# A change to a kernel

A Trainium2 kernel in raw Bass. Each change is traced through the code before it is run; then its result is given, and at the end why.

## The inputs

From the reference program:

~~~python
kernel_name = 'mk_gnn_preln_d4_gnn_r8_f8f24a'
~~~

The reference program's inputs, by name, type and shape:

~~~text
x: float32 [6250, 64]
src: int32 [206250]
dst: int32 [206250]
edge_attr_5: float32 [206250, 5]
edge_attr_64: float32 [206250, 64]
edge_weight: float32 [206250]
L0_gnn_W1: float32 [64, 64]
L0_gnn_b1: float32 [64]
L0_gnn_W2: float32 [64, 64]
L0_gnn_b2: float32 [64]
L0_gnn_W3: float32 [64, 64]
L0_gnn_b3: float32 [64]
L1_gnn_W1: float32 [64, 64]
L1_gnn_b1: float32 [64]
L1_gnn_W2: float32 [64, 64]
L1_gnn_b2: float32 [64]
L2_gnn_Wh: float32 [64, 64]
L2_gnn_bh: float32 [64]
L2_gnn_Wm: float32 [64, 64]
L2_gnn_bm: float32 [64]
L2_gnn_We: float32 [192, 64]
L2_gnn_be: float32 [64]
L2_gnn_Wl: float32 [64, 64]
L2_gnn_r1_W1: float32 [64, 64]
L2_gnn_r1_b1: float32 [64]
L2_gnn_r1_W2: float32 [64, 64]
L2_gnn_r1_b2: float32 [64]
L2_gnn_r2_W1: float32 [64, 64]
L2_gnn_r2_b1: float32 [64]
L2_gnn_r2_W2: float32 [64, 64]
L2_gnn_r2_b2: float32 [64]
L2_gnn_r3_W1: float32 [64, 64]
L2_gnn_r3_b1: float32 [64]
L2_gnn_r3_W2: float32 [64, 64]
L2_gnn_r3_b2: float32 [64]
L3_gnn_W_lin: float32 [64, 128]
L3_gnn_b_lin: float32 [128]
L3_gnn_W_edge: float32 [5, 128]
L3_gnn_b_edge: float32 [128]
L3_gnn_att: float32 [1, 2, 128]
L3_gnn_bias: float32 [64]
~~~

## The kernel

This version passes the check below. Parts that the changes do not touch are left out, as marked.

~~~python
from contextlib import ExitStack
import concourse.bass as bass
from concourse import mybir
F32 = mybir.dt.float32
BF16 = mybir.dt.bfloat16
F16 = mybir.dt.float16
I32 = mybir.dt.int32
ALU = mybir.AluOpType
ACT = mybir.ActivationFunctionType
AX = mybir.AxisListType
P = 128
D = 64
N = 6250
E = 206250
NH = -(-N // P)
NP = NH * P
LAST = N - (NH - 1) * P
U = 8
BC = 96
NB = -(-E // (P * BC))
CE = NB * BC
EP = CE * P
EI = CE // (2 * U)
PAIR = 2 * P
TMAX = (E + NH * (PAIR - 1)) // P
TT = -(-TMAX // (4 * U)) * 4 * U
TI = TT // (2 * U)
TX = TT + 2 * U
SLOTS = TT * P
PAD_LO = 200.0
S5 = 8
E1, L1 = 10, 10 + D
RW = 10 + 2 * D
NG = TT // U
OFF = 4
LAG = 8
MASK = -1e25
RD = 2
NB5 = 5
HEADS = 2
LN_EPS = 1e-5
SLOPE = 0.2
BIG = 1e30
CH = 4
CHUNKS = [(c, min(CH, NH - c)) for c in range(0, NH, CH)]
NCH = len(CHUNKS)
LH = D + NB5 + 1
LA = HEADS * LH
HW = HEADS * D + HEADS
KA = D + 1 + NB5
TQ = TT // 4
PAIRS = U // 2
HI_BITS = 6
assert NG % 8 == 0 and NH <= 1 << HI_BITS and PAIRS * HI_BITS <= 24 and TQ <= 512
PW = HEADS * D + 2 * HEADS
TAIL = HEADS * (NB5 + 1)
MS, ND = 256, 512
NBS, NBD = -(-NP // MS), -(-NP // ND)
SD = 16
NBLK = NBS * SD + SD - 2
BLK = MS // P * ND
PAD_NODE = 6400
W = 8
TRIO = 3 * W
TRIOS = CE // TRIO
BATCHES = CE // W
GROUPS = CE // U
BITS = 32
THR = float(BITS - 2)
LATER = 1.0 / 64
G_PUT = 42
PUT_LOOPS = TRIOS // 4
HALF = 8
H_LOOP = 4 * TRIO // 4
H_REST = GROUPS - HALF * H_LOOP
assert CE % (4 * TRIO) == 0 and N <= PAD_NODE < 1 << 13 and PAD_NODE // P >= NH and PAD_NODE // MS == NBS
assert PUT_LOOPS == 2 * HALF + 1 and 0 <= H_REST < GROUPS
PART = 5
FULL = NBD - 1
TAILS = [(0, 0, 13), (0, 13, 12), (1, 0, 13), (1, 13, 11)]
PARTS = FULL * PART + len(TAILS)
LASTSUB = (NP - FULL * ND) // P
DUOS = FULL // 2
# ... lines 84 to 86 left out
EV_PQ, EV_ATT, EV_TAIL = 5, 7, 8
class Chain:
    def __init__(self, eng, sem):
        self.eng, self.sem, self.n, self.base = eng, sem, 0, None
    def __call__(self, ins):
        ins.then_inc(self.sem, 1)
        self.n += 1
        self.eng.wait_ge(self.sem, self.n if self.base is None else self.base + self.n)
def build(nc, a, out):
    ctx = ExitStack()
    with ctx:
        def sb(name, shape, dt=F32):
            return ctx.enter_context(nc.sbuf_tensor(name, shape, dt))
        def sem(name):
            return ctx.enter_context(nc.semaphore(name))
        adj = nc.dram_tensor("adj", (NBLK, P, BLK), F32).ap()
        rec_src = nc.dram_tensor("rec_src", (SLOTS, RW), F32).ap()
        q_table = [nc.dram_tensor(f"q_table{k}", (NP, D), F32).ap() for k in range(2)]
        lo_row = nc.dram_tensor("lo_row", (TT, P), BF16).ap()
        h_table = nc.dram_tensor("h_table", (NP, HW), F32).ap()
        b_row = nc.dram_tensor("b_row", (4, 2 * U * P), F32).ap()
        pen_row = nc.dram_tensor("pen_row", (1, NG * 10), F32).ap()
        w5_rows = nc.dram_tensor("w5_rows", (HEADS, NB5), F32).ap()
# ... lines 110 to 132 left out
        FT = [arena[0:D, n * NP:(n + 1) * NP] for n in range(3)]
# ... lines 134 to 144 left out
        gat8 = [arena[:, aend + n * U * HW:aend + (n + 1) * U * HW].rearrange("p (u w) -> p u w", u=U) for n in range(8)]
# ... lines 146 to 183 left out
        excess, own, first, elsewhere, trash = [dup_i[:, n] for n in range(5)]
# ... lines 185 to 196 left out
        ring_i = sb("ring_i", [P, 8, U], I32)
# ... lines 198 to 223 left out
        gat4 = [gat_flat[:, n * U * D:(n + 1) * U * D].rearrange("p (u d) -> p u d", u=U) for n in range(4)]
# ... lines 225 to 245 left out
        same = [ctx.enter_context(nc.psum_tensor(f"same{n}", [P, W * P], F32)) for n in range(2)]
        bank = [same[n // 2][:, n % 2 * 512:(n % 2 + 1) * 512] for n in range(4)]
        bank += [ctx.enter_context(nc.psum_tensor(f"bank{n}", [P, 512], F32)) for n in range(4, 8)]
        w_conv = [sb(f"w_conv{k}", [2 * D, D]) for k in range(5)]
        b_conv = [sb(f"b_conv{k}", [2 * D, 1]) for k in range(5)]
        CONVS = ["L0_gnn_W1", "L0_gnn_W2", "L0_gnn_W3", "L1_gnn_W1", "L1_gnn_W2"]
        MLPS = ["h", "r1_1", "r1_2", "m", "r2_1", "r2_2", "r3_1", "r3_2"]
# ... lines 253 to 308 left out
        v_oh = sem("v_oh")
        a_far = sem("a_far")
        a_oh = sem("a_oh")
        p_hist = sem("p_hist")
        p_hist_end = sem("p_hist_end")
        v_hist = sem("v_hist")
        dve_ln = sem("dve_ln")
        act_ln = sem("act_ln")
        v_h = sem("v_h")
        n_tr = sem("n_tr")
        n_cp = sem("n_cp")
        n_mm = sem("n_mm")
        n_ev = sem("n_ev")
        d_table = sem("d_table")
        f_mm = sem("f_mm")
        f_act = sem("f_act")
        f_res = sem("f_res")
        v_ones = sem("v_ones")
        p_pre = sem("p_pre")
        a_pre = sem("a_pre")
        p_lot = sem("p_lot")
        a_lot = sem("a_lot")
        d_lo = sem("d_lo")
        l_idx = sem("l_idx")
        l_gat = [sem(f"l_gat{n}") for n in range(4)]
        l_pay = [sem(f"l_pay{n}") for n in range(4)]
        l_lo = [sem(f"l_lo{n}") for n in range(4)]
        l_abs = sem("l_abs")
        l_oht = sem("l_oht")
        l_oh = sem("l_oh")
        l_mm = sem("l_mm")
        l_q1 = sem("l_q1")
        l_z = sem("l_z")
        l_fn = sem("l_fn")
        l_msg = sem("l_msg")
        l_out = sem("l_out")
        l_add = sem("l_add")
        v_wz = sem("v_wz")
        v_w5 = sem("v_w5")
        d_w5 = sem("d_w5")
        v_pen = sem("v_pen")
        d_pen = sem("d_pen")
        t_gat = [sem(f"t_gat{n}") for n in range(8)]
        t_rec = [sem(f"t_rec{n}") for n in range(8)]
        t_lo = [sem(f"t_lo{n}") for n in range(4)]
        t_bb = [sem(f"t_bb{n}") for n in range(2)]
        d_bst = sem("d_bst")
        t_idx = sem("t_idx")
        t_b = sem("t_b")
        t_bt = sem("t_bt")
        t_cb = sem("t_cb")
        t_abs = sem("t_abs")
        t_rel = sem("t_rel")
        t_m = sem("t_m")
        t_ai = sem("t_ai")
        t_nt = sem("t_nt")
        t_mm = sem("t_mm")
        t_s = sem("t_s")
        t_ex = sem("t_ex")
        t_w = sem("t_w")
        t_oh = sem("t_oh")
        t_out = sem("t_out")
        t_add = sem("t_add")
        t_step = sem("t_step")
        d_out = sem("d_out")
        W_LOADS = 4 * len(CONVS) + 2 * len(MLPS) + 15
        def hold(eng, s, value):
            eng.wait_ge(s, value)
            eng.sem_inc(s_passed, 1)
        def live(i, n):
            return not isinstance(i, int) or 0 <= i * 8 + n < NG
        def eights(eng, body):
            for n in range(-8, 8):
                body(0, n)
            with eng.Fori(1, NG // 8 - 1) as i:
                for n in range(8):
                    body(i, n)
            for n in range(8):
                body(NG // 8 - 1, n)
        def nth(i, n, lag=LAG):
            return i * 8 + (n + 1 + lag)
        def buckets(eng, t, i, q, per=2):
            word = eng.value_load(hi_row[t][0:1, bass.ds(i * per + q, 1)], min_val=0, max_val=(1 << 24) - 1)
            return [nc.s_assert_within((word >> (HI_BITS * p)) & ((1 << HI_BITS) - 1), 0, NH - 1,
                                       skip_runtime_bounds_check_because="the chip packed bucket numbers below NH")
                    for p in range(PAIRS)]
        def conv_groups(k, duo, part):
            at = (k * DUOS + duo) * PART + part
            upto = lambda n: G_PUT + n * (GROUPS - G_PUT) // (5 * DUOS * PART)
            return range(upto(at), upto(at + 1))
        block = ctx.enter_context(nc.Block())
        def nodes_rows(t):
            return t.rearrange("(h l) d -> l h d", l=P)
        @block.sync
        def _(sp):
# ... lines 404 to 410 left out
            def load_rows(i, j, r):
                for b in range(3):
                    at = bass.ds(i * (2 * TRIO * P) + (j * TRIO + b * W) * P, W * P)
                    for n in range(2):
                        sp.dma_start(rows_i[r][b * BITS + n * 16:b * BITS + n * 16 + 13, :],
                                     rows_of[n][:, at].to_broadcast([13, W * P])).then_inc(s_rows[r], 16)
# ... lines 417 to 435 left out
            for k in range(5):
# ... lines 437 to 443 left out
                for n, (half, s0, m) in enumerate(TAILS):
                    sp.wait_ge(e_part, k * PARTS + FULL * PART + n + 1)
                    sp.dma_start(tail_ring[n][:, 0:m], by_dst[:, FULL, s0:s0 + m, half * ND:half * ND + P]).then_inc(d_adj[n], 16)
            for q in range(2):
                sp.wait_ge(d_scat[q], EI * 16 * U)
            sp.dma_start(tabs[1][:, 0:TT, :], rec_src.rearrange("(p t) r -> p t r", p=P)[:, :, 0:RD]).then_inc(d_tab, 16)
            def store_table(stage_, table, tile):
                sp.wait_ge(n_ev, NCH * (stage_ + 1))
                sp.dma_start(nodes_rows(table), tile).then_inc(d_table, 16)
            rec = rec_src.rearrange("(p t) r -> p t r", p=P)
            sp.wait_ge(a_lot, 4)
# ... lines 455 to 459 left out
            def load_edges(k, i, n):
                sp.dma_start(pay4[n], rec[:, bass.ds(i * (4 * U) + n * U, U), :]).then_inc(l_pay[n], 16)
                sp.dma_start(lo_bc[n], lo_rows[bass.ds(i * 4 + n, 1), :].to_broadcast([P, U * P])).then_inc(l_lo[n], 16)
            def load_all_edges(k):
                if k:
                    sp.wait_ge(f_res, NCH * 4)
                    sp.wait_ge(l_msg, NG + OFF)
                    sp.wait_ge(l_oht, NG + OFF)
                for n in range(4):
                    load_edges(k, 0, n)
                with sp.Fori(1, NG // 4) as i:
                    for n in range(4):
                        sp.wait_ge(l_msg, i * 4 + (k * NG + n - 3 + OFF))
                        sp.wait_ge(l_oht, i * 4 + (k * NG + n - 3 + OFF))
                        load_edges(k, i, n)
# ... lines 475 to 477 left out
            sp.wait_ge(n_ev, NCH * (EV_ATT + 1))
            sp.dma_start(nodes_rows(h_table), proj[:, :, 0:HW]).then_inc(d_table, 16)
            sp.dma_start(pen10, pen_row.to_broadcast([P, NG * 10])).then_inc(d_pen, 16)
            def scores(i, n):
# ... lines 482 to 502 left out
        def _(pool):
            nc.gpsimd.memset(ident[:], 0.0).then_inc(s_const, 1)
            nc.gpsimd.memset(ones[:], 1.0).then_inc(s_const, 1)
            nc.gpsimd.memset(x[:, NH - 1, :], 0.0).then_inc(s_x0, 1)
            nc.gpsimd.iota(iota_lo[:], [[1, P]], base=0, channel_multiplier=0,
                           allow_small_or_imprecise_dtypes=True).then_inc(s_const, 1)
# ... lines 509 to 512 left out
            nc.gpsimd.iota(dup[:, 4:6].rearrange("p n (b t) -> p n b t", t=W)[:, 1], [[0, 3], [-1, W]], base=W - 1, channel_multiplier=0,
                           allow_small_or_imprecise_dtypes=True).then_inc(s_const, 1)
            nc.gpsimd.iota(trash.rearrange("p (b t) -> p b t", t=W), [[0, 3], [P, W]], base=0, channel_multiplier=1).then_inc(s_const, 1)
            nc.gpsimd.iota(bit_no[:], [[1, 1]], base=0, channel_multiplier=1).then_inc(s_const, 1)
            nc.gpsimd.iota(neg_p[:], [[1, 1]], base=0, channel_multiplier=-1,
                           allow_small_or_imprecise_dtypes=True).then_inc(s_const, 1)
            pool.wait_ge(s_const, 9)
            nc.gpsimd.affine_select(out=ident[:], in_=ident[:], compare_op=ALU.not_equal, fill=1.0,
                                    base=0, pattern=[[-1, P]], channel_multiplier=1).then_inc(s_const, 1)
            nc.gpsimd.affine_select(out=tri[:], in_=ones[:], compare_op=ALU.is_gt, fill=0.0,
                                    base=0, pattern=[[1, P]], channel_multiplier=-1).then_inc(s_const, 1)
            nc.gpsimd.iota(tile_iota, [[1, TT]], base=0, channel_multiplier=0,
                           allow_small_or_imprecise_dtypes=True).then_inc(s_tiles, 1)
            pool.sem_inc(p_put, 12)
            counts = adj.rearrange("c p (x o) -> (c p x) o", o=1)
            def record(q, u):
                nc.gpsimd.indirect_dma_start(
                    rec_src, bass.IndirectOffsetOnAxis(ring_i[:, q, u:u + 1], 0), pay[:, q, u, :], None,
                    bounds_check=SLOTS - 1, oob_is_err=False).then_inc(d_scat[q], 16)
            def group(number, q):
                hold(pool, a_ring, number + 1)
                for u in range(U):
                    record(q, u)
            def batch(i, b, between=True):
# ... lines 537 to 540 left out
                    nc.gpsimd.indirect_dma_start(
                        counts, bass.IndirectOffsetOnAxis(put_at[:, b // 3 % 4, c:c + 1], 0), put_n[:, b // 3 % 4, c:c + 1], None,
                        compute_op=ALU.add).then_inc(d_put, 16)
                if between:
                    if b % 4 == 0:
                        hold(pool, a_ring, i * 6 + (b // 4 - 5))
                    for u in range(b % 4 * 2, b % 4 * 2 + 2):
                        record(b // 4 % 2, u)
                pool.wait_ge(d_put, i * (24 * W * 16) + (b + 1) * W * 16)
                pool.sem_inc(p_put, 1)
            pool.wait_ge(s_blank, 16 * (NBS + 1))
            for b in range(24):
                batch(0, b, between=False)
            pool.wait_ge(s_filled, 16)
            with pool.Fori(1, BATCHES // 24) as i:
                for b in range(24):
                    batch(i, b)
            for b in range(12):
                batch(BATCHES // 24, b, between=False)
            with pool.Fori(G_PUT // 2, GROUPS // 2) as i:
                for q in range(2):
                    group(i * 2 + q, q)
            for q in range(2):
                pool.wait_ge(d_scat[q], EI * 16 * U)
            for k in range(2):
                pool.wait_ge(d_table, 16 * (1 + k))
                with pool.Fori(0, NG // 4) as i:
                    for n in range(4):
                        hold(pool, l_idx, i * 4 + (k * NG + n + 1))
                        for u in range(U):
                            nc.gpsimd.indirect_dma_start(
                                gat4[n][:, u, :], None, q_table[k],
                                bass.IndirectOffsetOnAxis(ring_i[:, n, u:u + 1], 0)).then_inc(l_gat[n], 16)
            pool.wait_ge(d_table, 16 * 3)
            with pool.Fori(0, NG // 8) as i:
                for n in range(8):
                    hold(pool, t_idx, nth(i, n))
                    for u in range(U):
                        nc.gpsimd.indirect_dma_start(
                            gat8[n][:, u, :], None, h_table,
                            bass.IndirectOffsetOnAxis(ring_i[:, n, u:u + 1], 0)).then_inc(t_gat[n], 16)
        @block.scalar
        def _(act):
            def load(dst, src):
                act.dma_start(dst, src).then_inc(s_w, 16)
                loads[0] += 1
            loads = [0]
            row = lambda v: v.rearrange("(o d) -> o d", o=1)
            for k, name in enumerate(CONVS):
                for n in range(2):
                    load(halves(w_conv[k], n), a[name])
                    load(halves(b_conv[k], n), a[name.replace("W", "b")].rearrange("(d o) -> d o", o=1))
            for m in MLPS:
                wn, bn = mlp_name[m]
                load(w_mlp[m][:], a["L2_gnn_" + wn])
                load(b_mlp[m][:], a["L2_gnn_" + bn].rearrange("(d o) -> d o", o=1))
            load(w_pq[:, 0:D], a["L2_gnn_We"][0:D, :])
            load(w_pq[:, D:2 * D], a["L2_gnn_We"][D:2 * D, :])
            act.wait_ge(v_wz, 1)
            load(w_ew[0:D, HEADS:HEADS + D], a["L2_gnn_We"][2 * D:3 * D, :])
            load(w_ew[0:D, HEADS + D:HEADS + 2 * D], a["L2_gnn_Wl"])
            load(w_ew[D:D + 1, HEADS:HEADS + D], row(a["L2_gnn_be"]))
            load(w_ha[:, 0:HEADS * D], a["L3_gnn_W_lin"])
            load(b_ha[:, 0:HEADS * D], row(a["L3_gnn_b_lin"]).to_broadcast([P, HEADS * D]))
            load(hs_flat[:, 0:o5],
# ... lines 606 to 628 left out
            def load_attr(pair, q):
                act.dma_start(attr_in[q][0:D, :], at64[:, bass.ds(pair * (2 * U * P) + q * U * P, U * P)]).then_inc(d_attr[q], 16)
                act.dma_start(attr_in[q][D + 1:KA, :], at5t[:, bass.ds(pair * (2 * U * P) + q * U * P, U * P)]).then_inc(d_attr[q], 16)
                act.dma_start(a5[:, q], at5[:, bass.ds(pair * (2 * U) + q * U, U), :]).then_inc(d_attr[q], 16)
# ... lines 633 to 648 left out
            def next_record(pair, q, more=True):
                hold(act, d_scat[q], pair * (16 * U))
                fill_record(pair, q, more)
            def low_digits(key, column, number, q):
                act.wait_ge(p_hist, number + 1)
                for u in range(U):
                    last = act.activation(bh_lo[:, q, u, :], iota_lo[:], ACT.Abs, bias=lo_f[key][:, bass.ds(column + u, 1)], scale=-1.0)
                last.then_inc(a_far, 1)
                act.wait_ge(a_far, number + 1)
                act.activation(bh_lo[:, q], bh_lo[:, q], ACT.Relu, bias=1.0, scale=-1.0).then_inc(a_oh, 1)
            def digits_of(key, i, first, m):
                low_digits(key, i * (H_LOOP * U) + (first + m) * U, i * H_LOOP + (key * GROUPS + first + m), m % 2)
            def digits_between():
                for n in range(H_REST):
                    low_digits(0, (GROUPS - H_REST + n) * U, GROUPS - H_REST + n, n % 2)
                for n in range(H_REST):
                    low_digits(1, n * U, GROUPS + n, n % 2)
            def fill_start():
                act.wait_ge(s_filled, 16)
                act.wait_ge(v_ones, 1)
                act.sem_inc(a_pre, 2)
                for q in range(2):
                    load_attr(0, q)
            def root(n):
                act.wait_ge(dve_ln, n + 1)
                act.activation(stat[:], stat2[:], ACT.Sqrt).then_inc(act_ln, 1)
            def node_copies(tr, ev, dst, rows):
                for c, (_, n) in enumerate(CHUNKS):
                    act.wait_ge(n_tr, NCH * tr + c + 1)
                    if c >= 2:
                        act.wait_ge(n_mm, NCH * ev + c - 1)
                    act.copy(dst[0:rows, c % 2, 0:n * P], bank[c % 2][0:rows, 0:n * P]).then_inc(n_cp, 1)
            def digits_and_records(key, i, first, fresh=False):
                for m in range(2 * H_LOOP):
                    low_digits(key, i * (2 * H_LOOP * U) + (first + m) * U, i * (2 * H_LOOP) + (key * GROUPS + first + m), m % 2)
                    if m % 8 == 7:
                        g = m // 8
                        if fresh and g < 2:
                            fill_record(0, g)
                        else:
                            next_record(i * 3 + (g // 2 - 3), g % 2)
# ... lines 690 to 703 left out
            def outputs(k):
                fn = ACT.Identity if k in (2, 4) else ACT.Relu
                for n in range(DUOS):
                    for part in range(PART):
                        for g in conv_groups(k, n, part):
                            next_record(g // 2, g % 2, more=g + 2 < GROUPS)
                    act.wait_ge(e_scaled, k * (DUOS + 1) + n + 1)
                    cols = out_t[:, n * ND:(n + 1) * ND]
                    act.activation(cols, cols, fn, bias=b_conv[k][:, 0:1]).then_inc(a_out, 1)
                act.wait_ge(e_scaled, (k + 1) * (DUOS + 1))
                act.activation(out_tail, out_tail, fn, bias=b_conv[k][0:D, 0:1]).then_inc(a_out, 1)
# ... lines 715 to 739 left out
            def layer_act(j, m, dst):
                for c, (c0_, n) in enumerate(CHUNKS):
                    act.wait_ge(f_mm, NCH * j + c + 1)
                    act.activation(dst[:, c0_ * P:(c0_ + n) * P], bank[2 + c % 2][0:D, 0:n * P], ACT.Silu,
                                   bias=b_mlp[m][:, 0:1]).then_inc(f_act, 1)
            def propagate_act(k):
                G = k * NG
                def distance(i, n):
                    act.wait_ge(l_lo[n], i * 16 + (k * (NG // 4) * 16 + 16))
                    act.activation(lo_bc[n], lo_bc[n], ACT.Abs, bias=neg_p[:, 0:1]).then_inc(l_abs, 1)
                def onehot_rows(i, n):
                    act.wait_ge(l_abs, i * 4 + (G + n + 1))
                    act.wait_ge(l_mm, i * 4 + (G + n - 1 + OFF))
                    act.activation(oht[n % 2], lo_bc[n], ACT.Relu, bias=1.0, scale=-1.0).then_inc(l_oht, 1)
                def silu(i, n):
                    act.wait_ge(l_z, i * 4 + (G + n + 1 + OFF))
                    act.wait_ge(l_out, i * 4 + (G + n - 1 + OFF))
                    act.activation(msg[n % 2], gat4[n], ACT.Silu).then_inc(l_fn, 1)
                def group(i, n, left=4):
                    if left > 2:
                        distance(i + (n + 2) // 4, (n + 2) % 4)
                    if left > 1:
                        onehot_rows(i + (n + 1) // 4, (n + 1) % 4)
                    silu(i, n)
# ... lines 764 to 783 left out
            def scores(i, n):
                if live(i, n):
                    act.wait_ge(t_s, nth(i, n))
                    act.activation(score[n % 4], score[n % 4], ACT.Exp).then_inc(t_ex, 1)
                if live(i, n + 2):
                    act.wait_ge(t_bt, nth(i, n + 2))
                    act.wait_ge(d_bst, nth(i, n) * 16)
                    act.copy(b_sb[n % 2], bank[n % 2][0:2 * U, 0:P]).then_inc(t_cb, 1)
                    his = buckets(act, 1, i, n + 2, 8)
                    for b in range(PAIRS):
                        last = act.copy(nt[(n + 2) % 4][:, 0:2, b + 1], ai_tab[:, bass.ds(his[b] * HEADS, HEADS)])
                    last.then_inc(t_ai, 1)
                    act.wait_ge(t_abs, nth(i, n + 2))
                    act.wait_ge(t_mm, nth(i, n))
                    act.activation(oht_l3[n % 2], lo_l3[(n + 2) % 4], ACT.Relu, bias=1.0, scale=-1.0).then_inc(t_rel, 1)
                if live(i, n + 3):
# ... lines 800 to 805 left out
        def _(pe):
# ... lines 807 to 817 left out
            def edge_terms(pair, q):
                pe.wait_ge(d_attr[q], pair * 48 + 48)
                for b in range(4):
                    pe.wait_ge(a_pre, pair * 8 + (q * 4 + b + 1))
                    for j in range(2):
                        at = attr_in[q][:, (2 * b + j) * P:(2 * b + j + 1) * P]
                        last = mm(bank[4 + b % 2][:, j * (RW - S5):(j + 1) * (RW - S5)], at, w_ew[:], start=True, stop=True)
                    last.then_inc(p_pre, 1)
            def hist_group(number, q):
                pe.wait_ge(v_oh, number + 1)
                pe.wait_ge(a_oh, number + 1)
                for u in range(U):
                    last = mm(bank[6][:, 0:NH], bh_lo[:, q, u, :], bh_hi[:, q, u, :], start=False, stop=False)
                last.then_inc(p_hist, 1)
            def hist_begin(key):
                if key:
                    pe.wait_ge(v_hist, key)
                mm(bank[6][:, 0:NH], zero_bf[:, 0:P], zero_bf[:, 0:NH], start=True, stop=False)
            def hist_end(key):
                mm(bank[6][:, 0:NH], zero_bf[:, 0:P], zero_bf[:, 0:NH], start=False, stop=True).then_inc(p_hist_end, 1)
            def transposes(tr, wait_h, src=h, width=D):
                def chunk(c):
                    c0_, n = CHUNKS[c]
                    if c == 0:
                        pe.wait_ge(v_h, wait_h)
                    if c >= 2:
                        pe.wait_ge(n_cp, NCH * tr + c - 1)
                    for j in range(n):
                        last = nc.tensor.transpose(bank[c % 2][0:width, j * P:(j + 1) * P], src[:, c0_ + j, :], ident[:])
                    last.then_inc(n_tr, 1)
                return chunk
# ... lines 849 to 864 left out
            def spread_dinv():
                for c, (c0_, n) in enumerate(CHUNKS):
                    duo, half = c // 2, c % 2
                    if c >= 4 and half == 0:
                        pe.wait_ge(a_dinv, duo - 1 if duo < DUOS else DUOS)
                    b = bank[duo % 2] if duo < DUOS else bank[2]
                    for j in range(n):
                        last = mm(halves(b, half)[:, j * P:(j + 1) * P], dinv[:, c0_ + j:c0_ + j + 1].to_broadcast([P, D]), ident[:],
                                  start=True, stop=True)
                    if half or duo == DUOS:
                        last.then_inc(p_dinv, 1)
            def conv(k):
                for duo in range(DUOS):
                    sums = [halves(bank[6 + duo % 2], n) for n in range(2)]
                    seq = k * (DUOS + 1) + duo
                    if seq >= 2:
                        pe.wait_ge(e_scaled, seq - 1 if duo >= 2 else k * (DUOS + 1))
                    for part in range(PART):
                        g = duo * 2 * PART + part * 2
# ... lines 884 to 906 left out
                for n, (half, s0, cells) in enumerate(TAILS):
# ... lines 908 to 910 left out
                    if n < len(TAILS) - 1:
                        last.then_inc(e_part, 1)
                mm(sums, hs[:, NH - 1, :], ident[:], start=False, stop=True).then_inc(e_part, 1)
            def out_chunk(c, j):
                if c == 2 * DUOS:
                    return out_tail
                return halves(out_t, c % 2)[:, c // 2 * ND + j * P:c // 2 * ND + (j + 1) * P]
            def project_out(k):
                for c, (_, n) in enumerate(CHUNKS):
                    if c % 2 == 0:
                        pe.wait_ge(a_out, (k - 1) * (DUOS + 1) + c // 2 + 1)
                    if c >= 2:
                        pe.wait_ge(n_ev, NCH * k + c - 1)
                    for j in range(n):
                        last = mm(bank[2 + c % 2][:, j * D:(j + 1) * D], out_chunk(c, j), halves(w_conv[k], c % 2), start=True, stop=True)
                    last.then_inc(n_mm, 1)
            def back(k, tr):
                for c, (_, n) in enumerate(CHUNKS):
                    if c % 2 == 0:
                        pe.wait_ge(a_out, k * (DUOS + 1) + c // 2 + 1)
                    if c >= 2:
                        pe.wait_ge(n_cp, NCH * tr + c - 1)
                    for j in range(n):
                        o = c % 2 * D
                        last = nc.tensor.transpose(bank[c % 2][:, j * D:(j + 1) * D], out_chunk(c, j), ident[o:o + D, o:o + D])
                    last.then_inc(n_tr, 1)
            def same_edges():
                def tile(i, n):
                    trio, t = n // TRIO, n % W
                    rows = bits[trio % 2][n % TRIO // W * BITS:(n % TRIO // W + 1) * BITS]
                    if n % TRIO == 0:
                        pe.wait_ge(v_bits, i * 4 + (trio + 1))
                    pe.wait_ge(v_same, i * (4 * TRIO) + (n + 1))
                    for half in range(2):
                        mm(bank[2 * (n % 2) + half], rows[:, t * P:(t + 1) * P], rows[:, half * 512:(half + 1) * 512],
                           start=True, stop=half != t // 4)
                    mm(same[n % 2][:, t * P:(t + 1) * P], ident16[:], later16[:], start=False, stop=True).then_inc(p_same, 1)
                def stretch(i, first):
                    for n in range(4 * TRIO):
                        tile(i, n)
                        if n % 4 == 3 and first is not None:
                            hist_group(i * H_LOOP + (first + n // 4), n // 4 % 2)
                def two_stretches(i, first):
                    for n in range(8 * TRIO):
                        tile(i * 2, n)
                        if n % 4 == 3:
                            hist_group(i * (2 * H_LOOP) + (first + n // 4), n // 4 % 2)
                        if n % 32 == 31:
                            edge_terms(i * 3 + (n // 64 - 3), n // 32 % 2)
# ... lines 960 to 1005 left out
            def layer_pe(j, m, src, ready, value):
                pe.wait_ge(ready, value)
                for c, (c0_, n) in enumerate(CHUNKS):
                    if c >= 2:
                        pe.wait_ge(f_act, NCH * j + c - 1)
                    mm(bank[2 + c % 2][0:D, 0:n * P], w_mlp[m][:], src[:, c0_ * P:(c0_ + n) * P],
                       start=True, stop=True).then_inc(f_mm, 1)
            def propagate(k):
                G = k * NG
                def look_up(i, n):
                    word = i * 4 + n
                    his = buckets(pe, 1, i, n, 4)
                    pe.wait_ge(l_oht, word + (G + 1 + OFF))
                    pe.wait_ge(l_z, word + (G - 1 + OFF))
                    for u in range(U):
                        last = mm(bank[4 + n % 2][:, u * D:(u + 1) * D], oht[n % 2][:, u * P:(u + 1) * P],
                                  hs_flat[:, bass.ds(his[u // 2] * D, D)], start=True, stop=True)
                    last.then_inc(l_mm, 1)
                def sums(i, n):
                    word = i * 4 + n
                    pe.wait_ge(l_oh, word + (G + 1))
                    pe.wait_ge(l_msg, word + (G + 1 + OFF))
                    pe.wait_ge(l_add, i * (4 * PAIRS) + (n + G - 1 + OFF) * PAIRS)
                    for u in range(U):
                        last = mm(bank[6 + n % 2][:, u // 2 * D:(u // 2 + 1) * D], onehot[:, n % 2, u, :],
                                  msg[n % 2][:, u, :], start=u % 2 == 0, stop=u % 2 == 1)
                    last.then_inc(l_out, 1)
# ... lines 1033 to 1041 left out
            def ft(c, j):
                return FT[1][:, (c * CH + j) * P:(c * CH + j + 1) * P]
# ... lines 1044 to 1069 left out
            def scores(i, n):
                if live(i, n + 2):
                    pe.wait_ge(t_b, nth(i, n + 2))
                    pe.wait_ge(t_cb, nth(i, n))
                    nc.tensor.transpose(bank[n % 2][0:2 * U, 0:P], b_e[(n + 2) % 4], ident[:]).then_inc(t_bt, 1)
                if live(i, n + 1):
                    pe.wait_ge(t_nt, nth(i, n + 1))
                    pe.wait_ge(t_rel, nth(i, n + 1))
                    pe.wait_ge(t_s, nth(i, n - 1))
                    for u in range(U):
                        last = mm(bank[6 + (n + 1) % 2][:, u * 4:(u + 1) * 4], oht_l3[(n + 1) % 2][:, u * P:(u + 1) * P],
                                  nt[(n + 1) % 4][:, :, u // 2 + 1], start=True, stop=True)
                    last.then_inc(t_mm, 1)
                if live(i, n):
                    pe.wait_ge(t_w, nth(i, n))
                    pe.wait_ge(t_oh, nth(i, n))
                    pe.wait_ge(t_add, nth(i, n - 2) * 8)
                    for u in range(U):
                        o = u // 2 % 2 * LA
# ... lines 1089 to 1095 left out
        def _(dve):
            v = nc.vector
            do = Chain(dve, v_ch)
            def wide(ap, width):
                return ap.unsqueeze(2).to_broadcast([P, ap.shape[1], width])
# ... lines 1101 to 1195 left out
            def hist_group(key, column, number, q):
                dve.wait_ge(p_hist, number + 1)
                cols = bass.ds(column, U)
                v.tensor_tensor(bh_hi[:, q], iota_hi[:].unsqueeze(1).to_broadcast([P, U, NH]),
                                wide(hi_f[key][:, cols], NH), ALU.is_equal).then_inc(v_oh, 1)
            def hist_end(key):
                dve.wait_ge(p_hist_end, key + 1)
                do(v.tensor_copy(degree[key][:], bank[6][:, 0:NH]))
                dve.sem_inc(v_hist, 1)
# ... lines 1205 to 1214 left out
            def norm_relu(n):
                do(v.tensor_reduce(stat[:], x[:], AX.X, ALU.add))
                do(v.tensor_scalar(stat[:], stat[:], 1.0 / D, None, ALU.mult))
                do(v.tensor_tensor(h[:], x[:], wide(stat[:], D), ALU.subtract))
                do(v.tensor_tensor(acc[:], h[:], h[:], ALU.mult))
                do(v.tensor_reduce(stat2[:], acc[:], AX.X, ALU.add))
                v.tensor_scalar(stat2[:], stat2[:], 1.0 / D, LN_EPS, ALU.mult, ALU.add).then_inc(dve_ln, 1)
                dve.wait_ge(act_ln, n + 2)
                do(v.reciprocal(stat2[:], stat[:]))
                do(v.tensor_tensor(h[:], h[:], wide(stat2[:], D), ALU.mult))
                v.tensor_scalar(h[:], h[:], 0.0, None, ALU.max).then_inc(v_h, 1)
            def same_edges():
                post = Chain(dve, v_post)
                def prepare(i, k):
                    r = k % 2
                    dve.wait_ge(s_rows[r], i * 192 + (k // 2 + 1) * 96)
                    v.tensor_scalar(rows_i[r], rows_i[r], bit_mask[0:3 * BITS, 0:1], None, ALU.bitwise_and).then_inc(v_and, 1)
                    dve.wait_ge(v_and, i * 4 + (k + 1))
                    v.tensor_scalar(bits[r], rows_i[r], bit_scale[0:3 * BITS, 0:1], 1.0, ALU.mult, ALU.subtract).then_inc(v_bits, 1)
                def count(i, k, n):
                    t, r, c = n % W, k % 2, n
                    no = k * TRIO + n
                    seen, out_ = same[no % 2], junk[no % 2]
                    dve.wait_ge(p_same, i * (4 * TRIO) + (no + 1))
                    dve.wait_ge(v_same, i * (4 * TRIO) + (no + 1))
                    last = v.tensor_scalar(out_[:, 0:(t + 1) * P], seen[:, 0:(t + 1) * P], THR, 0.0, ALU.max, ALU.add,
                                           accum_out=s_upto[r][:, c:c + 1])
                    if t < W - 1:
                        last = v.tensor_scalar(out_[:, (t + 1) * P:W * P], seen[:, (t + 1) * P:W * P], THR, 0.0, ALU.max, ALU.add,
                                               accum_out=s_past[r][:, c:c + 1])
                    last.then_inc(v_same, 1)
                def place(i, k):
# ... lines 1247 to 1259 left out
                    v.tensor_tensor(put_at[:, k], elsewhere, trash, ALU.bitwise_xor).then_inc(v_put, 1)
                def stretch(i, key=None, first=0):
                    for k in range(4):
                        prepare(i, k + 1)
                        for n in range(TRIO):
                            count(i, k, n)
                            m = (k * TRIO + n) // 4
                            if n % 4 == 3 and key is not None:
                                hist_group(key, i * (H_LOOP * U) + (first + m) * U, i * H_LOOP + (key * GROUPS + first + m), m % 2)
                        place(i, k)
# ... lines 1270 to 1306 left out
            for k in range(5):
# ... lines 1308 to 1326 left out
                if k in (2, 4):
                    for c, (c0_, n) in enumerate(CHUNKS):
                        dve.wait_ge(n_tr, NCH * (1 if k == 2 else 3) + c + 1)
                        xs = x[:, c0_:c0_ + n, :]
                        v.tensor_tensor(xs, xs, bank[c % 2][:, 0:n * D].rearrange("p (h d) -> p h d", d=D), ALU.add)\
                            .then_inc(n_cp, 1)
                    dve.wait_ge(n_cp, NCH * (2 if k == 2 else 4))
                    norm_relu(1 if k == 2 else 2)
            dve.wait_ge(d_tab, 16)
            do(v.memset(tabs[1][:, TT:TX, 0], 0.0))
            do(v.memset(tabs[1][:, TT:TX, 1], PAD_LO))
            def propagate(k):
                if k:
                    dve.wait_ge(d_table, 16)
                for c, (c0_, n) in enumerate(CHUNKS):
                    dve.wait_ge(n_mm, NCH * (EV_PQ + k) + c + 1)
                    pq = bank[2 + c % 2][:, 0:n * 2 * D].rearrange("p (h d) -> p h d", d=2 * D)
                    do(v.tensor_copy(hs[:, c0_:c0_ + n, :], pq[:, :, 0:D]))
                    v.tensor_copy(acc[:, c0_:c0_ + n, :], pq[:, :, D:2 * D]).then_inc(n_ev, 1)
                if k == 1:
                    for c, (c0_, n) in enumerate(CHUNKS):
                        dve.wait_ge(n_tr, NCH * TR_BACK + c + 1)
                        xs = x[:, c0_:c0_ + n, :]
                        v.tensor_tensor(xs, xs, bank[c % 2][:, 0:n * D].rearrange("p (h d) -> p h d", d=D), ALU.add)\
                            .then_inc(n_cp, 1)
                dve.wait_ge(d_table, 16 * (1 + k))
                do(v.memset(acc[:], 0.0))
                G = k * NG
                def index(i, n):
                    v.tensor_copy(ring_i[:, n, :], tabs[1][:, bass.ds(i * (4 * U) + n * U, U), 0]).then_inc(l_idx, 1)
                def onehot_columns(i, n):
                    dve.wait_ge(l_out, i * 4 + (G + n - 1 + OFF))
                    for u0 in (0, U // 2):
                        last = v.tensor_tensor(onehot[:, n % 2, u0:u0 + U // 2], iota_lo[:].unsqueeze(1).to_broadcast([P, U // 2, P]),
                                               wide(tabs[1][:, bass.ds(i * (4 * U) + (n * U + u0), U // 2), 1], P), ALU.is_equal)
                    last.then_inc(l_oh, 1)
                def edge_part(i, n):
                    landed = i * (16 * U) + (k * (NG // 4) * 16 * U + 16 * U)
                    dve.wait_ge(l_gat[n], landed)
                    dve.wait_ge(l_pay[n], i * 16 + (k * (NG // 4) * 16 + 16))
                    v.tensor_tensor(gat4[n], gat4[n], pay4[n][:, :, E1:E1 + D], ALU.add).then_inc(l_q1, 1)
                def node_part(i, n):
                    dve.wait_ge(l_q1, i * 4 + (G + n + 1))
                    dve.wait_ge(l_mm, i * 4 + (G + n + 1 + OFF))
                    v.tensor_tensor(gat4[n], gat4[n], bank[4 + n % 2][:].rearrange("p (u d) -> p u d", d=D), ALU.add)\
                        .then_inc(l_z, 1)
                def message(i, n):
                    dve.wait_ge(l_fn, i * 4 + (G + n + 1))
                    v.tensor_tensor(msg[n % 2], msg[n % 2], pay4[n][:, :, L1:RW], ALU.mult).then_inc(l_msg, 1)
                adds = Chain(dve, l_add)
                def gather_sums(i, n):
                    his = buckets(dve, 1, i, n, 4)
                    dve.wait_ge(l_out, i * 4 + (G + n + 1 + OFF))
                    adds.base, adds.n = i * (4 * PAIRS) + (G + n + OFF) * PAIRS, 0
                    for p in range(PAIRS):
                        o = acc_flat[:, bass.ds(his[p] * D, D)]
                        adds(v.tensor_tensor(o, o, bank[6 + n % 2][:, p * D:(p + 1) * D], ALU.add))
                def group(i, n, first=False, more=True, last=False):
                    node_part(i, n)
                    if not last:
                        onehot_columns(i + (n + 1) // 4, (n + 1) % 4)
                        edge_part(i + (n + 1) // 4, (n + 1) % 4)
                    message(i, n)
                    if more:
                        index(i + 1, n)
                    if not first:
                        gather_sums(i - 1 if n == 0 else i, (n - 1) % 4)
# ... lines 1394 to 1405 left out
            def residual(j, n, other):
                for c, (c0_, m) in enumerate(CHUNKS):
                    dve.wait_ge(f_act, NCH * j + c + 1)
                    cols = slice(c0_ * P, (c0_ + m) * P)
                    v.tensor_tensor(FT[1][:, cols], FT[1][:, cols], other[:, cols], ALU.add).then_inc(f_res, 1)
# ... lines 1411 to 1423 left out
            do(v.tensor_tensor(x[:], x[:], acc[:], ALU.add))
            norm_relu(3)
            for c, (c0_, n) in enumerate(CHUNKS):
                dve.wait_ge(n_mm, NCH * EV_ATT + c + 1)
                m = min(n, 3)
                last = v.tensor_tensor(proj[:, c0_:c0_ + m, :],
                                       bank[2 + c % 2][:, 0:m * PW].rearrange("p (h d) -> p h d", d=PW),
                                       b_ha[:].unsqueeze(1).to_broadcast([P, m, PW]), ALU.add)
                if n > 3:
                    do(last)
                    last = v.tensor_tensor(proj[:, c0_ + 3, :], bank[4 + c % 2][:, 0:PW], b_ha[:], ALU.add)
                last.then_inc(n_ev, 1)
            dve.wait_ge(n_ev, NCH * (EV_ATT + 1))
            do(v.tensor_copy(ai_tab.rearrange("p (h t) -> p h t", t=HEADS), proj[:, :, HW:PW]))
            do(v.memset(acc_a, 0.0))
            do(v.memset(nt[3], -BIG))
            dve.wait_ge(d_pen, 32)
            dve.wait_ge(d_table, 16 * 3)
            sums = acc_a.rearrange("p (h w) -> p h w", w=LA)
            STEPS = 8
            by_edge = lambda t: t.rearrange("p (h u) -> p u h", h=HEADS)
            def index(i, n):
                v.tensor_copy(ring_i[:, n % 8, :], tabs[1][:, bass.ds(i * (8 * U) + n * U, U), 0]).then_inc(t_idx, 1)
            def edge_scores(i, n):
                dve.wait_ge(t_gat[n % 8], i * (16 * U) + (n // 8 * 16 * U + 16 * U))
                dve.wait_ge(t_rec[n % 8], i * 16 + (n // 8 * 16 + 16))
                v.tensor_tensor(by_edge(b_e[n % 4]), gat8[n % 8][:, :, HEADS * D:HW], rec8[n % 8][:, :, S5:S5 + HEADS],
                                ALU.add).then_inc(t_b, 1)
            by_head = lambda t: t.rearrange("p (h e) -> p h e", h=HEADS)
            def seen(n):
                return bank[6 + n % 2][:, 0:4 * U].rearrange("p (u k) -> p u k", k=4)
            def pen(i, n):
                return pen10[:, bass.ds(i * 80 + n * 10, 10)]
            def alpha_sum(i, n):
                dve.wait_ge(t_b, nth(i, n))
                dve.wait_ge(t_mm, nth(i, n))
                v.tensor_tensor(by_edge(s_tmp), by_edge(b_e[n % 4]), seen(n)[:, :, 0:2], ALU.add).then_inc(t_step, 1)
            def alpha_leak(i, n):
                v.scalar_tensor_tensor(s_rel, s_tmp, SLOPE, s_tmp, ALU.mult, ALU.max).then_inc(t_step, 1)
            def alpha_less(i, n):
                v.tensor_tensor(score[n % 4][:, 0:2 * U].rearrange("p (u h) -> p u h", h=HEADS), by_edge(s_rel),
                                seen(n)[:, :, 2:4], ALU.subtract).then_inc(t_s, 1)
            def mask_scores(i, n):
                dve.wait_ge(t_bb[n % 2], i * 64 + (n // 2 * 16 + 16))
                dve.wait_ge(t_abs, nth(i, n))
                for b in range(PAIRS):
                    e = slice(b * 2 * P, (b + 1) * 2 * P)
                    far = lo_l3[n % 4][:, e].unsqueeze(1).to_broadcast([P, HEADS, 2 * P])
                    last = v.scalar_tensor_tensor(by_head(masked)[:, :, e], far, MASK, by_head(b_bc[n % 2])[:, :, e], ALU.mult, ALU.add)
                last.then_inc(t_m, 1)
            def pair_max(i, n):
                dve.wait_ge(t_m, nth(i, n))
                v.tensor_reduce(cand[n % 2][:, :, 1:5], masked.rearrange("p (h a e) -> p h a e", h=HEADS, a=PAIRS), AX.X, ALU.max)\
                    .then_inc(t_step, 1)
            def max_node(i, n):
                dve.wait_ge(t_ai, nth(i, n))
                c = cand[n % 2][:, :, 1:5]
                v.tensor_tensor(c, c, nt[n % 4][:, 0:2, 1:5], ALU.add).then_inc(t_step, 1)
            def max_leak(i, n):
                c = cand[n % 2][:, :, 1:5]
                v.scalar_tensor_tensor(c, c, SLOPE, c, ALU.mult, ALU.max).then_inc(t_step, 1)
            def max_carry(i, n):
                dve.wait_ge(t_nt, nth(i, n - 1))
                v.tensor_copy(cand[n % 2][:, :, 0], nt[(n - 1) % 4][:, 2:4, 4]).then_inc(t_step, 1)
            def max_scan(i, n):
                v.tensor_tensor_scan(nt[n % 4][:, 2:4, :].rearrange("p k a -> p (k a)"), pen(i, n),
                                     cand[n % 2].rearrange("p h a -> p (h a)"), 0.0, ALU.add, ALU.max).then_inc(t_nt, 1)
            def max_old(i, n):
                dve.wait_ge(t_nt, nth(i, n))
                v.tensor_tensor(m_old, nt[n % 4][:, 2:4, 0:4], pen(i, n).rearrange("p (h a) -> p h a", h=HEADS)[:, :, 1:5], ALU.add)\
                    .then_inc(t_step, 1)
            def max_less(i, n):
                v.tensor_tensor(score[n % 4][:, 2 * U:3 * U].rearrange("p (h a) -> p h a", h=HEADS), m_old,
                                nt[n % 4][:, 2:4, 1:5], ALU.subtract).then_inc(t_step, 1)
            def weighted(i, n):
                dve.wait_ge(t_ex, nth(i, n))
                ex = score[n % 4][:, 0:2 * U].rearrange("p (u h) -> p u h", h=HEADS).unsqueeze(3)
                w = wrow[n % 2]
                for u0 in (0, U // 2):
                    us = slice(u0, u0 + U // 2)
                    v.tensor_tensor(w[:, us, :, 0:D], gat8[n % 8][:, us, 0:HEADS * D].rearrange("p u (h d) -> p u h d", h=HEADS),
                                    ex[:, us].to_broadcast([P, U // 2, HEADS, D]), ALU.mult)
                v.tensor_tensor(w[:, :, :, D:LH], rec8[n % 8][:, :, 2:8].unsqueeze(2).to_broadcast([P, U, HEADS, NB5 + 1]),
                                ex.to_broadcast([P, U, HEADS, NB5 + 1]), ALU.mult).then_inc(t_w, 1)
            def onehot_columns(i, n):
                for u0 in (0, U // 2):
                    last = v.tensor_tensor(onehot[:, n % 2, u0:u0 + U // 2], iota_lo[:].unsqueeze(1).to_broadcast([P, U // 2, P]),
                                           wide(tabs[1][:, bass.ds(i * (8 * U) + (n * U + u0), U // 2), 1], P), ALU.is_equal)
                last.then_inc(t_oh, 1)
            def sums_ready(i, n):
                dve.wait_ge(t_out, nth(i, n))
                return buckets(dve, 1, i, n, 8)
            def bucket_sum(i, n, his, k):
                b, hd = k // HEADS, k % HEADS
                dve.wait_ge(t_add, i * 64 + ((n + LAG) * 8 + k - 1))
                o = acc_a[:, bass.ds(his[b] * LA + hd * LH, LH)]
                new = bank[2 + 2 * (n % 2) + b // 2][:, b % 2 * LA + hd * LH:b % 2 * LA + (hd + 1) * LH]
                c = 2 * U + hd * 4 + b
                v.scalar_tensor_tensor(o, o, score[n % 4][:, c:c + 1], new, ALU.mult, ALU.add).then_inc(t_add, 1)
            def scores(i, n):
                now, ahead, past = live(i, n), live(i, n + 1), live(i, n - 1)
                def step(k):
                    dve.wait_ge(t_step, i * (8 * STEPS) + ((n + 8) * STEPS + k))
                def add(k):
                    if past:
                        bucket_sum(i, n - 1, his, k)
# ... lines 1530 to 1605 left out
def kernel(**inputs):
# ... lines 1607 to 1611 left out
    for name, value in inputs.items():
# ... lines 1613 to 1615 left out
        if name in ("src", "dst"):
# ... lines 1617 to 1619 left out
            aps[name + "_t"] = nc.dram_tensor("in_" + name + "_t", t.shape, mybir.dt.from_np(t.dtype), kind="ExternalInput").ap()
        elif name in ("edge_attr_5", "edge_attr_64"):
            v = np.concatenate([v, np.zeros((EP - E, v.shape[1]), v.dtype)])
            if name == "edge_attr_5":
                t = np.ascontiguousarray(v.reshape(P, CE, NB5).transpose(2, 1, 0)).reshape(NB5, CE * P)
                arrays["in_edge_attr_5t"] = t
                aps["edge_attr_5t"] = nc.dram_tensor("in_edge_attr_5t", t.shape, mybir.dt.from_np(t.dtype), kind="ExternalInput").ap()
# ... lines 1627 to 1629 left out
        aps[name] = nc.dram_tensor("in_" + name, v.shape, mybir.dt.from_np(v.dtype), kind="ExternalInput").ap()
    out = nc.dram_tensor("out", (N, D), F32, kind="ExternalOutput").ap()
# ... lines 1632 to 1634 left out
~~~

## The check

Each version is built for the chip and then run in the instruction-level simulator with its race detector on. The run must end, and the outputs must be finite and agree with the reference within bounds. A version can fail by a data race, a semaphore race, a deadlock, NaN or inf, wrong values, a read of memory that it has not written, or a refusal by the build. The simulator fills memory that was never written with NaN and refuses most reads of bytes that still belong to an earlier tile.

## Change 1, to the kernel above

~~~diff
--- before.py
+++ after.py
@@ -36,6 +36,7 @@
 LAG = 8
 MASK = -1e25
 RD = 2
+HALF_GROUP = U // 2
 NB5 = 5
 HEADS = 2
 LN_EPS = 1e-5
@@ -330,7 +331,7 @@
         a_lot = sem("a_lot")
         d_lo = sem("d_lo")
         l_idx = sem("l_idx")
-        l_gat = [sem(f"l_gat{n}") for n in range(4)]
+        l_gat = [[sem(f"l_gat{n}_{half}") for half in range(2)] for n in range(4)]
         l_pay = [sem(f"l_pay{n}") for n in range(4)]
         l_lo = [sem(f"l_lo{n}") for n in range(4)]
         l_abs = sem("l_abs")
@@ -348,7 +349,7 @@
         d_w5 = sem("d_w5")
         v_pen = sem("v_pen")
         d_pen = sem("d_pen")
-        t_gat = [sem(f"t_gat{n}") for n in range(8)]
+        t_gat = [[sem(f"t_gat{n}_{half}") for half in range(2)] for n in range(8)]
         t_rec = [sem(f"t_rec{n}") for n in range(8)]
         t_lo = [sem(f"t_lo{n}") for n in range(4)]
         t_bb = [sem(f"t_bb{n}") for n in range(2)]
@@ -562,23 +563,33 @@
                     group(i * 2 + q, q)
             for q in range(2):
                 pool.wait_ge(d_scat[q], EI * 16 * U)
+            def gathers(table, rows, landed, i, n, before, first):
+                for u in range(U):
+                    half = u // HALF_GROUP
+                    if u % HALF_GROUP == 0 and not first:
+                        hold(pool, landed[(n - 1) % len(landed)][half], i * (16 * HALF_GROUP) + before)
+                    nc.gpsimd.indirect_dma_start(
+                        rows[n][:, u, :], None, table,
+                        bass.IndirectOffsetOnAxis(ring_i[:, n, u:u + 1], 0)).then_inc(landed[n][half], 16)
+            def node_rows(k, i, n, first=False):
+                hold(pool, l_idx, i * 4 + (k * NG + n + 1))
+                gathers(q_table[k], gat4, l_gat, i, n, (k * (NG // 4) + (n > 0)) * 16 * HALF_GROUP, first)
             for k in range(2):
                 pool.wait_ge(d_table, 16 * (1 + k))
-                with pool.Fori(0, NG // 4) as i:
+                for n in range(4):
+                    node_rows(k, 0, n, first=k == 0 and n == 0)
+                with pool.Fori(1, NG // 4) as i:
                     for n in range(4):
-                        hold(pool, l_idx, i * 4 + (k * NG + n + 1))
-                        for u in range(U):
-                            nc.gpsimd.indirect_dma_start(
-                                gat4[n][:, u, :], None, q_table[k],
-                                bass.IndirectOffsetOnAxis(ring_i[:, n, u:u + 1], 0)).then_inc(l_gat[n], 16)
+                        node_rows(k, i, n)
+            def score_rows(i, n, first=False):
+                hold(pool, t_idx, nth(i, n))
+                gathers(h_table, gat8, t_gat, i, n, (n > 0) * 16 * HALF_GROUP, first)
             pool.wait_ge(d_table, 16 * 3)
-            with pool.Fori(0, NG // 8) as i:
+            for n in range(8):
+                score_rows(0, n, first=n == 0)
+            with pool.Fori(1, NG // 8) as i:
                 for n in range(8):
-                    hold(pool, t_idx, nth(i, n))
-                    for u in range(U):
-                        nc.gpsimd.indirect_dma_start(
-                            gat8[n][:, u, :], None, h_table,
-                            bass.IndirectOffsetOnAxis(ring_i[:, n, u:u + 1], 0)).then_inc(t_gat[n], 16)
+                    score_rows(i, n)
         @block.scalar
         def _(act):
             def load(dst, src):
@@ -1361,8 +1372,8 @@
                                                wide(tabs[1][:, bass.ds(i * (4 * U) + (n * U + u0), U // 2), 1], P), ALU.is_equal)
                     last.then_inc(l_oh, 1)
                 def edge_part(i, n):
-                    landed = i * (16 * U) + (k * (NG // 4) * 16 * U + 16 * U)
-                    dve.wait_ge(l_gat[n], landed)
+                    for landed in l_gat[n]:
+                        dve.wait_ge(landed, i * (16 * HALF_GROUP) + (k * (NG // 4) + 1) * 16 * HALF_GROUP)
                     dve.wait_ge(l_pay[n], i * 16 + (k * (NG // 4) * 16 + 16))
                     v.tensor_tensor(gat4[n], gat4[n], pay4[n][:, :, E1:E1 + D], ALU.add).then_inc(l_q1, 1)
                 def node_part(i, n):
@@ -1445,7 +1456,8 @@
             def index(i, n):
                 v.tensor_copy(ring_i[:, n % 8, :], tabs[1][:, bass.ds(i * (8 * U) + n * U, U), 0]).then_inc(t_idx, 1)
             def edge_scores(i, n):
-                dve.wait_ge(t_gat[n % 8], i * (16 * U) + (n // 8 * 16 * U + 16 * U))
+                for landed in t_gat[n % 8]:
+                    dve.wait_ge(landed, i * (16 * HALF_GROUP) + (n // 8 + 1) * 16 * HALF_GROUP)
                 dve.wait_ge(t_rec[n % 8], i * 16 + (n // 8 * 16 + 16))
                 v.tensor_tensor(by_edge(b_e[n % 4]), gat8[n % 8][:, :, HEADS * D:HW], rec8[n % 8][:, :, S5:S5 + HEADS],
                                 ALU.add).then_inc(t_b, 1)
~~~

### Trace

1. The diff, in order.
 - `HALF_GROUP = U // 2` is a new constant, 4.
 - `l_gat` goes from 4 semaphores to a 4 by 2 list, and `t_gat` from 8 to an 8 by 2 list.
 - On the pool, `gathers`, `node_rows` and `score_rows` replace the two gather loops. They touch `ring_i`, `gat4`, `gat8`, `q_table`, `h_table`, `l_idx`, `t_idx` and `s_passed`. Trip 0 is peeled and the `Fori` starts at 1.
 - On the vector engine, `edge_part` and `edge_scores` each wait on two semaphores where they waited on one.

2. Sizes. NH = 49. TMAX = (206250 + 49*255)//128 = 218745//128 = 1708, so TT = 54*32 = 1728 and NG = 216. The node phase therefore has NG//4 = 54 trips for each k, and the score phase has 27. A half group is 4 gathers of 16, so each half semaphore gains 64 per visit.

3. Does the split cover all eight edges? `half = u // HALF_GROUP` sends u = 0..3 to half 0 and u = 4..7 to half 1. Each gather carries `.then_inc(landed[n][half], 16)`, giving 4*16 = 64 on each half. Destinations are `rows[n][:, u, :]` and offsets `ring_i[:, n, u:u + 1]`, the same tiles and tables as in the removed lines. Every column keeps its writer.

4. Vector waits in the node phase: `i * (16 * HALF_GROUP) + (k * (NG // 4) + 1) * 16 * HALF_GROUP`.
 - k=0, i=0: 64, the first visit in full.
 - k=0, i=27: 28*64 = 1792, visit 28.
 - k=0, i=53: 54*64 = 3456.
 - k=1, i=0: 55*64 = 3520.
 - k=1, i=53: 108*64 = 6912, the final total.

 Both halves are waited for before `gat4[n]` is read. The Trainium skill's DMA page says an intermediate semaphore value does not tell which bytes landed; each value here is the sum of every increment issued so far on that half, so none is intermediate.

5. Can increments of the next visit meet those waits early? The next visit to slot n needs `hold(pool, l_idx, i * 4 + (k * NG + n + 1))`. The increment for trip i+1 comes from `index(i + 1, n)`, placed after `message(i, n)` in `group`, which is later in the vector stream than the waits of `edge_part(i, n)`. `message` also waits `l_fn`, which the scalar silu raises after reading `gat4[n]`. So the early increment, the overwrite of `gat4[n]` and the overwrite of `ring_i[:, n, :]` are all held back. The lines that start k=1 are left out of `propagate`, but the pool's l_idx value there, 216 + n + 1, is the old one.

6. The new pool holds in the node phase target `landed[(n - 1) % 4][half]` with value `i*64 + (k*54 + (n > 0))*64`.
 - k=0, i=0, n=0: skipped through `first`.
 - k=0, i=0, n=1: slot 0 at 64, one visit issued. Exact.
 - k=0, i=1, n=0: slot 3 at 64, one visit issued at i=0. Exact.
 - k=0, i=27, n=2: slot 1 at 28*64, 28 visits issued. Exact.
 - k=0, i=53, n=3: slot 2 at 54*64. Exact.
 - k=1, i=0, n=0: slot 3 at 54*64 = 3456, the total after k=0. Exact.
 - k=1, i=53, n=3: slot 2 at 108*64. Exact.

 None asks for more than has been issued.

7. Could a hold wait on something queued behind it? At u=0 it needs half 0 of the previous group, and at u=4 half 1 of the previous group. All eight of those gathers were issued before the present group began, and their completion needs no later pool instruction. The pool therefore stalls only for transfers already in flight. The vector engine's production of l_idx depends on earlier gathers, never on the current group being issued. No cycle arises.

8. Score phase. `nth(i, n)` is i*8 + n + 9, the same t_idx value as before; for i=0 it is a plain integer. The hold value is `i*64 + (n > 0)*64` on `t_gat[(n - 1) % 8]`.
 - i=0, n=0: skipped.
 - i=0, n=7: slot 6 at 64.
 - i=1, n=0: slot 7 at 64.
 - i=13, n=0: slot 7 at 832 = 13 visits.
 - i=26, n=7: slot 6 at 27*64 = 1728.

 All are exact totals. `first=True` is passed only at the very start, as the t_gat semaphores are new to this phase.

9. Vector side of the score phase: `i*64 + (n // 8 + 1)*64` on `t_gat[n % 8]`. For n=3 at i=5 it is 384 = 6 visits. If called with n=8 at i=5 it is slot 0 at 7*64, visit i+1 of slot 0. The old expression gave twice these values for twice the increments, so the halves agree. The callers in `scores` are partly left out; the mapping is arithmetically the same for any n they pass, negative ones included. Reuse of `gat8[n]` is still gated by t_idx, whose placement the change leaves alone.

10. Is peeling complete? Node trips are 0 plus 1..53, which is 54; score trips are 0 plus 1..26, which is 27. `node_rows(k, 0, n, ...)` runs inside the k loop after `pool.wait_ge(d_table, 16 * (1 + k))`, so table k is stored before its first gather. `score_rows(0, n)` follows the wait for 48. Both orders stand.

11. Does `s_passed` matter? Each hold adds 1. The new holds number 2*(432 + 216) less the 4 skipped, which is 1292. No printed line waits on `s_passed`, and its total stays far below d_put's 204*128 = 26112 in the same kernel. Its uses in left-out lines cannot be seen.

12. Semaphore supply. The change adds 4 + 8 = 12. The printed declarations from `v_oh` to `d_out` come to 92 before the change. Lines 253 to 308 hold the remainder, and one declaration per line there would leave the sum near 150 against the 256 the skill's overview gives. The exact total cannot be formed.

13. A remaining use of `l_gat[n]` or `t_gat[n]` as a single semaphore would break the build. Among printed lines only the pool's increments and the two vector waits name them, and all are converted. `pay`, `rec` and `lo` semaphores are separate names. Operand types are unchanged: indirect gathers from the pool queue into SBUF, legal as before.

14. Weighing. Every wait value matches a full issued total, no wait depends on later work, and both halves are awaited before each read. The riskiest new access is the hold at k=1, i=0, n=0 across the layer boundary; `(k * (NG // 4) + (n > 0)) * 16 * HALF_GROUP` gives 3456, exactly what slot 3 has received. The forecast is a pass, with leftover doubt only in unseen lines.

Verdict before the run: it passes the check (chance of passing: 92 in 100).

### Result

The version passed the check. It also gave the right result on a Trainium2 chip.

## Why change 1 passed

A near version failed with a semaphore race:

~~~text
SemaphoreRace: Pool (I-3735) waits for semaphore $170 l_gat0 >= 64, which can be met by Pool (I-3710) (incremented it to 16), Pool (I-3713) (incremented it to 32), Pool (I-3716) (incremented it to 48), Pool (I-3719) (incremented it to 64) and also by Pool (I-3722) (incremented it to 80), Pool (I-3725) (incremented it to 96), Pool (I-3728) (incremented it to 112), Pool (I-3731) (incremented it to 128): on hardware the wait may pass after either.
~~~

From that version to this one:

~~~diff
--- before.py
+++ after.py
@@ -332,5 +332,5 @@
         d_lo = sem("d_lo")
         l_idx = sem("l_idx")
-        l_gat = [sem(f"l_gat{n}") for n in range(4)]
+        l_gat = [[sem(f"l_gat{n}_{half}") for half in range(2)] for n in range(4)]
         l_pay = [sem(f"l_pay{n}") for n in range(4)]
         l_lo = [sem(f"l_lo{n}") for n in range(4)]
@@ -350,5 +350,5 @@
         v_pen = sem("v_pen")
         d_pen = sem("d_pen")
-        t_gat = [sem(f"t_gat{n}") for n in range(8)]
+        t_gat = [[sem(f"t_gat{n}_{half}") for half in range(2)] for n in range(8)]
         t_rec = [sem(f"t_rec{n}") for n in range(8)]
         t_lo = [sem(f"t_lo{n}") for n in range(4)]
@@ -564,15 +564,15 @@
             for q in range(2):
                 pool.wait_ge(d_scat[q], EI * 16 * U)
-            def gathers(table, rows, landed, slots, i, n, base, first):
+            def gathers(table, rows, landed, i, n, before, first):
                 for u in range(U):
+                    half = u // HALF_GROUP
                     if u % HALF_GROUP == 0 and not first:
-                        turn = 16 * U if n == 0 else 0
-                        hold(pool, landed[(n - 1) % slots], i * (16 * U) + (base - turn + (u + HALF_GROUP) * 16))
+                        hold(pool, landed[(n - 1) % len(landed)][half], i * (16 * HALF_GROUP) + before)
                     nc.gpsimd.indirect_dma_start(
                         rows[n][:, u, :], None, table,
-                        bass.IndirectOffsetOnAxis(ring_i[:, n, u:u + 1], 0)).then_inc(landed[n], 16)
+                        bass.IndirectOffsetOnAxis(ring_i[:, n, u:u + 1], 0)).then_inc(landed[n][half], 16)
             def node_rows(k, i, n, first=False):
                 hold(pool, l_idx, i * 4 + (k * NG + n + 1))
-                gathers(q_table[k], gat4, l_gat, 4, i, n, k * (NG // 4) * 16 * U, first)
+                gathers(q_table[k], gat4, l_gat, i, n, (k * (NG // 4) + (n > 0)) * 16 * HALF_GROUP, first)
             for k in range(2):
                 pool.wait_ge(d_table, 16 * (1 + k))
@@ -584,5 +584,5 @@
             def score_rows(i, n, first=False):
                 hold(pool, t_idx, nth(i, n))
-                gathers(h_table, gat8, t_gat, 8, i, n, 0, first)
+                gathers(h_table, gat8, t_gat, i, n, (n > 0) * 16 * HALF_GROUP, first)
             pool.wait_ge(d_table, 16 * 3)
             for n in range(8):
@@ -1373,6 +1373,6 @@
                     last.then_inc(l_oh, 1)
                 def edge_part(i, n):
-                    landed = i * (16 * U) + (k * (NG // 4) * 16 * U + 16 * U)
-                    dve.wait_ge(l_gat[n], landed)
+                    for landed in l_gat[n]:
+                        dve.wait_ge(landed, i * (16 * HALF_GROUP) + (k * (NG // 4) + 1) * 16 * HALF_GROUP)
                     dve.wait_ge(l_pay[n], i * 16 + (k * (NG // 4) * 16 + 16))
                     v.tensor_tensor(gat4[n], gat4[n], pay4[n][:, :, E1:E1 + D], ALU.add).then_inc(l_q1, 1)
@@ -1457,5 +1457,6 @@
                 v.tensor_copy(ring_i[:, n % 8, :], tabs[1][:, bass.ds(i * (8 * U) + n * U, U), 0]).then_inc(t_idx, 1)
             def edge_scores(i, n):
-                dve.wait_ge(t_gat[n % 8], i * (16 * U) + (n // 8 * 16 * U + 16 * U))
+                for landed in t_gat[n % 8]:
+                    dve.wait_ge(landed, i * (16 * HALF_GROUP) + (n // 8 + 1) * 16 * HALF_GROUP)
                 dve.wait_ge(t_rec[n % 8], i * 16 + (n // 8 * 16 + 16))
                 v.tensor_tensor(by_edge(b_e[n % 4]), gat8[n % 8][:, :, HEADS * D:HW], rec8[n % 8][:, :, S5:S5 + HEADS],
~~~

The easiest place to break is the new pool `hold` inside `gathers`, which waits for only half of the previous group after all eight of its gathers were issued. In the near version both halves counted on one `l_gat[n]`. For `k=0, i=0, n=1, u=0` its value was `(u + HALF_GROUP) * 16` = 64, while slot 0 already had eight gathers in flight, worth 128. The message names this: Pool I-3735 waits for `l_gat0 >= 64`, which I-3710 to I-3719 can meet and so can I-3722 to I-3731.

In this version `.then_inc(landed[n][half], 16)` gives each half its own semaphore. The same hold asks `l_gat0_0` for 64, and exactly four gathers of 16 have been issued on it, so only the full set meets it. The rule comes from the message; the Trainium skill's DMA page agrees, advising one semaphore per in-flight slot.

Later visits stay unambiguous: the pool's `hold(pool, l_idx, ...)` keeps visit i+1 of a slot behind `index(i + 1, n)`, which follows `edge_part(i, n)` on the vector engine. That engine waits on both halves, at 64 per visit, before reading `gat4[n]`. The `t_gat` lists follow the same pattern; the message names only `l_gat0`, and the old form's fault there is likely.

The trace in hindsight. The forecast was right. Step 6 decided it: each new hold asks for exactly what has been issued on its half, from 64 at the first hold to 3456 at the layer boundary. Steps 4 and 5 closed the vector waits and slot reuse.

One small slip in step 9: "7*64, visit i+1 of slot 0". With i=5 and counting as step 4 does, 448 is the seventh visit, i+2.

Step 12's "near 150" was a guess at left-out lines. The near message numbers `l_gat0` as $170; if ids run in declaration order, the last of the 92 printed would be $237 and 12 more would reach $249, so room is likely narrower than stated. The build settles that the semaphores fit. Steps 5, 9 and 11 also touched left-out lines; the pass supports them.

To carry over. When a wait is added for part of a group of DMAs already issued, check that every increment then issued on that semaphore is either counted in its value or ordered after the counted ones; if not, give each part its own semaphore and have the reader wait on all of them.
